# A change to a kernel

A Trainium2 kernel in Tile. Each change is traced through the code before it is run; then its result is given, and at the end why.

## The inputs

From the reference program:

~~~python
kernel_name = 'mk_conv_seq_d2_conv_nhwc256_111516'
def setup_inputs(seed: int = 0):
    np.random.seed(seed)
    _w = jnp.asarray
    def _rec_inputs():
        import jax
        import jax.numpy as jnp
        _gk = jax.random.key(seed)
        x = -0.0005207 + 1.001 * jax.random.normal(jax.random.fold_in(_gk, 1), (8, 32, 32, 256), jnp.float32)
        return x
    x = _rec_inputs()
    def _L0_conv_setup():
        import jax, jax.numpy as jnp
        import numpy as np
        N_CHANNELS = 256
        N_HEADS = 4
        key = jax.random.key(seed)
        k_x, k_qkv, k_out, k_b = jax.random.split(key, 4)
        C, h = (N_CHANNELS, N_HEADS)
        x = jax.random.normal(k_x, (8, 32, 32, C), dtype=jnp.float32)
        W_qkv = jax.random.normal(k_qkv, (C, h * C * 3), dtype=jnp.float32) * C ** (-0.5)
        W_out = jax.random.normal(k_out, (h * C, C), dtype=jnp.float32) * (h * C) ** (-0.5)
        b_out = jnp.zeros((C,), dtype=jnp.float32)
        return {'x': x, 'W_qkv': W_qkv, 'W_out': W_out, 'b_out': b_out}
    _L0_conv_all = _L0_conv_setup()
    _L0_conv_in = {k: v for k, v in _L0_conv_all.items() if k in ('W_qkv', 'W_out', 'b_out', )}
    del _L0_conv_all
    def _L1_conv_setup():
        import jax, jax.numpy as jnp
        import numpy as np
        key = jax.random.key(seed)
        ks = jax.random.split(key, 8)
        B, H, W, C = (4, 64, 64, 256)
        Ck = C // 8
        x = jax.random.normal(ks[0], (B, H, W, C), dtype=jnp.float32)
        Wf = jax.random.normal(ks[1], (C, Ck), dtype=jnp.float32) * (1.0 / np.sqrt(C))
        Wg = jax.random.normal(ks[2], (C, Ck), dtype=jnp.float32) * (1.0 / np.sqrt(C))
        Wh = jax.random.normal(ks[3], (C, C), dtype=jnp.float32) * (1.0 / np.sqrt(C))
        bf = jnp.zeros((Ck,), dtype=jnp.float32)
        bg = jnp.zeros((Ck,), dtype=jnp.float32)
        bh = jnp.zeros((C,), dtype=jnp.float32)
        gamma = jax.random.normal(ks[4], (), dtype=jnp.float32) * 0.1
        return {'x': x, 'Wf': Wf, 'bf': bf, 'Wg': Wg, 'bg': bg, 'Wh': Wh, 'bh': bh, 'gamma': gamma}
    _L1_conv_all = _L1_conv_setup()
    _L1_conv_in = {k: v for k, v in _L1_conv_all.items() if k in ('Wf', 'bf', 'Wg', 'bg', 'Wh', 'bh', 'gamma', )}
    del _L1_conv_all
    return {
        "x": x,
        "L0_conv_W_qkv": _L0_conv_in["W_qkv"],
        "L0_conv_W_out": _L0_conv_in["W_out"],
        "L0_conv_b_out": _L0_conv_in["b_out"],
        "L1_conv_Wf": _L1_conv_in["Wf"],
        "L1_conv_bf": _L1_conv_in["bf"],
        "L1_conv_Wg": _L1_conv_in["Wg"],
        "L1_conv_bg": _L1_conv_in["bg"],
        "L1_conv_Wh": _L1_conv_in["Wh"],
        "L1_conv_bh": _L1_conv_in["bh"],
        "L1_conv_gamma": _L1_conv_in["gamma"],
    }
~~~

## The kernel

This version passes the check below. Parts that the changes do not touch are left out, as marked.

~~~python
from contextlib import ExitStack
from functools import partial
import concourse.bass as bass
import concourse.tile as tile
from concourse import mybir
from concourse.bass import ts
from concourse import bass_isa
from concourse._compat import with_exitstack
F32 = mybir.dt.float32
AF = mybir.ActivationFunctionType
ALU = mybir.AluOpType
AX = mybir.AxisListType
PSUM = bass.MemoryType.PSUM
P = 128
@with_exitstack
def kernel_body(
    ctx: ExitStack,
    tc: tile.TileContext,
    x: bass.AP,
    w_qkv: bass.AP,
    w_out: bass.AP,
    b_out: bass.AP,
# ... lines 23 to 30 left out
):
    nc = tc.nc
    B, H, W, C = x.shape
    N = H * W
    HEADS = w_qkv.shape[1] // (3 * C)
    CK = w_f.shape[1]
    CC = C // P
    NT = N // P
    NB = 512
    NBLK = N // NB
    HT = NB // P
    HB = NB // 2
    HN = N // 2
    CV = C + 4
    SCALE = C ** (-0.5)
    SUM_LOW, SUM_HIGH = N / 8.0, N * 8.0
    x_v = x.rearrange("b h w c -> b (h w) c").rearrange("b (k p t) c -> b p k (t c)", p=P, t=HT)
    out_v = out.rearrange("b h w c -> b (h w) c").rearrange("b (k p t) c -> b p k (t c)", p=P, t=HT)
    const = ctx.enter_context(tc.tile_pool(name="const", bufs=1))
    pools = {}
    def open_pools(stack, name, sizes):
        made = {}
        for tag, bufs in sizes.items():
            psum = tag.startswith("ps")
            key = (tag if psum else "sb", bufs)
            if key not in made:
                more = dict(space=PSUM) if psum else {}
                made[key] = stack.enter_context(
                    tc.tile_pool(name=f"{name}_{key[0]}{bufs}", bufs=bufs, **more)
                )
            pools[tag] = made[key]
    def tile_of(tag, shape, name):
        return pools[tag].tile(shape, F32, tag=tag, name=name)
    rows, rows1 = {}, {}
    def load_x(b, parts=1):
        t = tile_of("rows", [P, NT, C], f"x_{b}")
        n = HT // parts
        for k in range(NBLK):
            for i in range(parts):
                nc.sync.dma_start(
                    t[:, k * HT + i * n : k * HT + (i + 1) * n, :].rearrange("p t c -> p (t c)"),
                    x_v[b][:, k, ts(i, n * C)],
                )
        rows[b] = t
    def identity():
        Q = 32
        t = const.tile([P, P], F32, tag="ident", name="ident")
        col = const.tile([P, Q], F32, tag="col", name="col")
        row = const.tile([P, Q], F32, tag="row", name="row")
        nc.vector.memset(col[:, 0:1], 0.0)
        w = 1
        while w < Q:
            nc.vector.tensor_scalar(col[:, w : 2 * w], col[:, :w], float(w), None, ALU.add)
            w *= 2
        nc.vector.transpose(row, col)
        nc.vector.memset(t, 0.0)
        for k in range(P // Q):
            r = ts(k, Q)
            nc.vector.tensor_tensor(t[r, r], col[r], row[r], ALU.is_equal)
        return t
    wqkv_v = w_qkv.rearrange("(cc p) d -> p cc d", p=P)
    wout_v = w_out.rearrange("(k p) c -> p k c", p=P)
    wh_sb = const.tile([P, CC, C], F32, tag="wh", name="wh_sb")
    wfg_sb = const.tile([P, CC, P], F32, tag="wfg", name="wfg_sb")
    bout_sb = const.tile([P, CC], F32, tag="bout", name="bout_sb")
    bfg_sb = const.tile([P, 1], F32, tag="bfg", name="bfg_sb")
    bh_sb = const.tile([P, C], F32, tag="bh", name="bh_sb")
    gamma_sb = const.tile([P, 1], F32, tag="gamma", name="gamma_sb")
    check = const.tile([P, NB], F32, tag="check", name="check")
    def load_rest():
        with nc.allow_non_contiguous_dma(reason="small bias vectors, loaded once"):
            nc.sync.dma_start(bout_sb, b_out.rearrange("(e p) -> p e", p=P))
            for r in range(P // CK):
                w, bias = (w_f, b_f) if r < P // CK // 2 else (w_g, b_g)
                nc.sync.dma_start(
                    wfg_sb[:, :, ts(r, CK)], w.rearrange("(cc p) k -> p cc k", p=P)
                )
                nc.sync.dma_start(bfg_sb[ts(r, CK), :], bias.unsqueeze(1))
            nc.sync.dma_start(wh_sb, w_h.rearrange("(cc p) d -> p cc d", p=P))
            nc.sync.dma_start(bh_sb, b_h.partition_broadcast(P))
            nc.sync.dma_start(gamma_sb, gamma.partition_broadcast(P))
    def copy_on(i, dst, src):
        if i % 2 == 0:
            nc.vector.tensor_copy(dst, src)
        else:
            nc.scalar.copy(dst, src)
    folded = {}
    weights = {}
    wblocks = {}
    def load_weights(h, tag):
        nw = CC * 3 * C
        t = tile_of(tag, [P, nw + CC * C], f"w_{h}")
        w = t[:, :nw].rearrange("p (c d) -> p c d", c=CC)
        wo = t[:, nw:].rearrange("p (c d) -> p c d", c=CC)
        nc.sync.dma_start(w, wqkv_v[:, :, ts(h, 3 * C)])
        nc.sync.dma_start(wo, wout_v[:, ts(h, CC), :])
        weights[h] = w, wo
    def sum_a(sums, a11, a12, a21, a22):
        tt = nc.vector.tensor_tensor
        s1, s2, s3, s4 = sums
# ... lines 131 to 135 left out
        ]
    def sum_b(sums, b11, b12, b21, b22):
        tt = nc.vector.tensor_tensor
        t1, t2, t3, t4 = sums
        return [
            partial(tt, t3, b22, b12, ALU.subtract),
            partial(tt, t1, b12, b11, ALU.subtract),
            partial(tt, t2, b22, t1, ALU.subtract),
            partial(tt, t4, b21, t2, ALU.subtract),
        ]
    def a_operands(blocks, sums):
        a11, a12, a21, a22 = blocks
        s1, s2, s3, s4 = sums
        return dict(zip((1, 2, 3, 4, 5, 6, 7), (a11, a12, s4, a22, s1, s2, s3)))
    def b_operands(blocks, sums):
        b11, b12, b21, b22 = blocks
        t1, t2, t3, t4 = sums
        return dict(zip((1, 2, 3, 4, 5, 6, 7), (b11, b21, b22, t4, t1, t2, t3)))
    def seven(name, width, parts, matmuls, outs, tags, copy, after=None):
        banks, sbs = {}, {}
        w = width // parts
        def bank(k):
            banks[k] = tile_of("ps", [P, NB], f"ps{k}_{name}")[:, :width]
        def product(k, number, first=False):
            for n, (i, lhsT, rhs) in enumerate(matmuls(number)):
                nc.tensor.matmul(
# ... lines 162 to 168 left out
        def scratch(k):
            sbs[k] = tile_of(tags[k], [P, width], f"{k}_{name}")
            return sbs[k]
        def shaped(ap):
            return ap.rearrange("p (k i) -> p k i", k=parts)
        def add(dst, k, other):
            nc.vector.tensor_tensor(dst, shaped(banks[k]), shaped(other), ALU.add)
        def one():
            for k, number in (("x", 1), ("y", 6), ("z", 5)):
                bank(k)
                product(k, number, True)
            nc.scalar.copy(scratch("e"), banks["x"])
            add(shaped(scratch("u")), "y", sbs["e"])
        def two():
            product("x", 2)
            product("y", 7)
            copy(outs["11"](), shaped(banks["x"]))
            add(shaped(scratch("v")), "y", sbs["e"])
            add(outs["22"](), "z", sbs["v"])
        def three():
            product("y", 4)
            product("z", 3)
            add(outs["21"](), "y", sbs["e"])
            add(outs["12"](), "z", sbs["u"])
            if after is not None:
                after()
        return [one, two, three]
    WIDE = dict(e="e", u="u", v="w")
    NARROW = dict(e="eh", u="uh", v="wh")
    def fold_weights(h):
        wT, hold = [], []
        folded[h] = []
        def turn(i, what):
            w, _ = weights[h]
            pt = tile_of("psm", [P, NB], f"pw{what}_{h}")
            for d in range(CC):
                for c in range(CC):
                    nc.tensor.transpose(
                        pt[:, d * C + c * P : d * C + (c + 1) * P],
                        w[:, c, i * C + d * P : i * C + (d + 1) * P],
                        ident,
                    )
            if i != 1:
                hold.append(tile_of(("m1", None, "y")[i], [P, N], f"w{what}T_{h}"))
            t = hold[-1][:, ts(i % 2, NB)]
            copy_on(i, t, pt)
            wT.append(t.rearrange("p (d c) -> p d c", d=CC))
        def multiply(i, what):
            wqT, wkT, wvT = wT
            pm = tile_of("psm", [P, NB], f"p{what}_{h}")
            for c in range(CC):
                for d in range(CC):
                    nc.tensor.matmul(
                        pm[:, ts(c, C)],
                        lhsT=(wqT, wvT)[i][:, d, ts(c, P)],
                        rhs=wkT[:, d, :] if i == 0 else weights[h][1][:, d, :],
                        start=(d == 0),
                        stop=(d == CC - 1),
                    )
            t = const.tile([P, CC, C], F32, tag=f"{what}{h}", name=f"{what}{h}")
            copy_on(i, t.rearrange("p c e -> p (c e)"), pm)
            folded[h].append(t)
            if i == 0:
                t4 = const.tile([P, 4, P], F32, tag=f"wt{h}", name=f"wt{h}")
                sums = [t4[:, k, :] for k in range(4)]
                blocks = [t[:, c, ts(e, P)] for c in range(CC) for e in range(CC)]
                run(sum_b(sums, *blocks))
                wblocks[h] = b_operands(blocks, sums)
        tasks = [partial(turn, i, what) for i, what in enumerate(("q", "k", "v"))]
        tasks += [partial(multiply, i, what) for i, what in enumerate(("wqk", "wvo"))]
        return tasks
    xT_of, x1T_of, xblocks, vblocks = {}, {}, {}, {}
    def transpose_rows(b, src, dst, layer):
        def task(k, c):
            if b not in dst:
                dst[b] = tile_of("xT", [P, CC, N], f"x{layer}T_{b}")
            pt = tile_of("psm", [P, NB], f"px{layer}_{b}_{k}_{c}")
            for t in range(HT):
                nc.tensor.transpose(
                    pt[:, ts(t, P)], src[b][:, k * HT + t, ts(c, P)], ident
                )
            copy_on(c, dst[b][:, c, ts(k, NB)], pt)
        return [partial(task, k, c) for k in range(NBLK) for c in range(CC)]
    def key_sums(b):
        made = {}
        def piece(i):
            if i == 0:
                xT = xT_of[b]
                t = tile_of("v", [P, 4, HN], f"xs_{b}")
                sums = [t[:, k, :] for k in range(4)]
                blocks = [xT[:, c, ts(k, HN)] for k in range(2) for c in range(CC)]
                made["l"] = sum_a(sums, *blocks)
                xblocks[b] = a_operands(blocks, sums)
            made["l"][i]()
        return [partial(piece, i) for i in range(4)]
    def value_sums(b):
        made = {}
        def piece(i):
            if i == 0:
                r = rows[b]
                t = tile_of("xt", [P, 3, NT // 2, P], f"xt_{b}")
                blocks = [r[:, ts(j, NT // 2), ts(c, P)] for j in range(2) for c in range(CC)]
                sums = [blocks[1]] + [t[:, k] for k in range(3)]
                made["l"] = sum_b(sums, *blocks)
                vblocks[b] = b_operands(blocks, sums)
            made["l"][i]()
        return [partial(piece, i) for i in range(4)]
    def project_T(name, w, width, src, evacuate):
        def task(k, d):
            m = min(P, width - d * P)
            pm = tile_of("psm", [P, NB], f"pm_{name}_{d}_{k}")
            for c in range(CC):
                nc.tensor.matmul(
                    pm[:m],
                    lhsT=w()[:, c, d * P : d * P + m],
                    rhs=src()[:, c, ts(k, NB)],
                    start=(c == 0),
                    stop=(c == CC - 1),
                )
            evacuate(d, k, pm[:m])
        return [
            partial(task, k, d) for k in range(NBLK) for d in range((width + P - 1) // P)
        ]
    def project_rows(name, w, src, evacuate):
        def task(t2):
            pm = tile_of("psm", [P, NB], f"pr_{name}_{t2}")
            for j in range(2):
                for c in range(CC):
                    nc.tensor.matmul(
                        pm[:, ts(j, C)],
                        lhsT=src()[:, c, ts(2 * t2 + j, P)],
                        rhs=w()[:, c, :],
                        start=(c == 0),
                        stop=(c == CC - 1),
                    )
            evacuate(t2, pm.rearrange("p (t c) -> p t c", c=C))
        return [partial(task, t2) for t2 in range(NT // 2)]
    def values_tile(name):
        v = tile_of("v", [P, NT, CV], name)
        nc.gpsimd.memset(v[:, :, C : C + 1], 1.0)
        return v
    class Layer0:
        def __init__(self, b, h):
            self.b, self.h, self.name = b, h, f"{b}_{h}"
            self.p, self.y, self.r = {}, {}, {}
        def queries(self):
            b, h = self.b, self.h
            def quarter(d, k):
                if d == 0 and k == 0:
                    self.q = tile_of("q", [P, CC, N], f"q_{self.name}")
                return self.q[:, d, ts(k, HN)].unsqueeze(1)
            def after():
                t = tile_of("qs", [P, 3, NBLK, HB], f"qs_{self.name}")
                q = self.q.rearrange("p c (k e i) -> p c e k i", k=NBLK, e=2)
                blocks = [q[:, c, e] for c in range(CC) for e in range(2)]
                sums = [blocks[1]] + [t[:, k] for k in range(3)]
                self.pieces = sum_b(sums, *blocks)
                self.blocks = b_operands(blocks, sums)
            def piece(k):
                self.pieces[k]()
            return seven(
                f"q_{self.name}", NB, 1,
                lambda number: [(0, wblocks[h][number], xblocks[b][number])],
                {
                    "11": lambda: quarter(0, 0), "12": lambda: quarter(1, 0),
                    "21": lambda: quarter(0, 1), "22": lambda: quarter(1, 1),
                },
                WIDE, nc.scalar.copy, after,
            ), [partial(piece, k) for k in range(4)]
        def scores(self, blk):
            half = NT // 2
            exp = partial(nc.scalar.activation, func=AF.Exp, scale=SCALE)
            tasks = []
            def p():
                if blk not in self.p:
                    self.p[blk] = tile_of("s", [P, NT, NB], f"p_{self.name}_{blk}")
                return self.p[blk]
            for g in range(0, half, 2):
                def out(j, e, g=g):
                    return p()[:, j * half + g : j * half + g + 2, ts(e, HB)]
                def after(g=g, out=out):
                    both = p()[:, half + g : half + g + 2, :]
                    exp(both, both)
                    exp(out(0, 1), out(0, 1))
                tasks += seven(
                    f"{self.name}_{blk}_{g}", NB, 2,
                    lambda number, g=g: [
                        (i, xblocks[self.b][number][:, ts(g + i, P)],
                         self.blocks[number][:, blk, :])
                        for i in range(2)
                    ],
                    {
                        "11": partial(out, 0, 0), "12": partial(out, 0, 1),
                        "21": partial(out, 1, 0), "22": partial(out, 1, 1),
                    },
                    WIDE, exp, after,
                )
            return tasks
        def sums(self, blk):
            n = f"{self.name}_{blk}"
            tt = nc.vector.tensor_tensor
            made = {}
            def start():
                half = NT // 2
                p = self.p[blk]
                blocks = [p[:, ts(j, half), ts(e, HB)] for e in range(2) for j in range(2)]
                t = tile_of("ss", [P, 2, half, HB], f"ss_{n}")
                s2 = tile_of("s2", [P, half, HB], f"s2_{n}")
                s3 = tile_of("s3", [P, half, HB], f"s3_{n}")
                sums = [t[:, 1], s2, s3, t[:, 0]]
                self.pblocks = a_operands(blocks, sums)
                made["t"], made["l"] = t, sum_a(sums, *blocks)
            def piece(i):
                if i == 0:
                    start()
                made["l"][i]()
            def first():
                t = made["t"]
                made["m"] = m = tile_of("m0", [P, 2, 2, HB], f"m_{n}")
                tt(m, t[:, :, 0:2, :], t[:, :, 2:4, :], ALU.add)
            def second():
                m = made["m"]
                made["r"] = r = tile_of("rs", [P, 2, HB], f"rs_{n}")
                tt(r, m[:, :, 0, :], m[:, :, 1, :], ALU.add)
                tt(r[:, 0, :], r[:, 0, :], r[:, 1, :], ALU.add)
                self.r[blk] = t = tile_of("rb", [P, NB], f"rb_{n}")
                nc.gpsimd.partition_all_reduce(
                    t, r.rearrange("p e i -> p (e i)"), P, bass_isa.ReduceOp.add
                )
            return [partial(piece, i) for i in range(4)] + [first, second]
        def invert(self, blk):
            r = self.r[blk]
            nc.vector.reciprocal(r, r)
            k = (self.b * HEADS + self.h) * NBLK + blk
            nc.sync.dma_start(check[k : k + 1, :], r[0:1, :])
        def products(self, blk):
            def out(c, e):
                if blk not in self.y:
                    self.y[blk] = tile_of("y", [P, CC, NB], f"y_{self.name}_{blk}")
                return self.y[blk][:, c, ts(e, HB)].unsqueeze(1)
            return seven(
                f"y_{self.name}_{blk}", HB, 1,
                lambda number: [
                    (0, vblocks[self.b][number][:, j, :], self.pblocks[number][:, j, :])
                    for j in range(NT // 2)
                ],
                {
                    "11": partial(out, 0, 0), "12": partial(out, 1, 0),
                    "21": partial(out, 0, 1), "22": partial(out, 1, 1),
                },
                NARROW, nc.scalar.copy,
            )
        def divide(self, blk):
            y = self.y[blk]
            nc.vector.tensor_tensor(
                y, y, self.r[blk].unsqueeze(1).broadcast_to([P, CC, NB]), ALU.mult
            )
        def project(self, blk):
            b = self.b
            def task(e):
                if b not in x1T_of:
                    x1T_of[b] = tile_of("xT", [P, CC, N], f"x1T_{b}")
                pm = tile_of("psm", [P, NB], f"po_{self.name}_{blk}_{e}")
                for c in range(CC):
                    nc.tensor.matmul(
                        pm,
                        lhsT=folded[self.h][1][:, c, ts(e, P)],
                        rhs=self.y[blk][:, c, :],
                        start=(c == 0),
                        stop=(c == CC - 1),
                    )
                acc = x1T_of[b][:, e, ts(blk, NB)]
                if self.h == 0:
                    nc.vector.scalar_tensor_tensor(
                        acc, pm, bout_sb[:, e : e + 1], xT_of[b][:, e, ts(blk, NB)],
                        ALU.add, ALU.add,
                    )
                else:
                    nc.vector.tensor_tensor(acc, acc, pm, ALU.add)
            return [partial(task, e) for e in range(CC)]
    class Layer1:
        scale = 1.0
        def __init__(self, b):
            self.b, self.name = b, f"{b}_l1"
            self.s = {}
        def store_fg(self, d, k, pm):
            low, high, n = slice(0, P // 2), slice(P // 2, P), ts(k, NB)
            for dst, own, other in ((self.f, low, high), (self.g, high, low)):
                nc.scalar.activation(dst[own, n], pm[own], AF.Identity, bias=bfg_sb[own])
                nc.vector.tensor_copy(dst[other, n], dst[own, n])
        def turn_back(self):
            b = self.b
            def task(t2):
                if t2 == 0:
                    rows1[b] = tile_of("rows", [P, NT, C], f"x1_{b}")
                pt = tile_of("psm", [P, NB], f"pt_{b}_{t2}")
                for j in range(2):
                    for c in range(CC):
                        nc.tensor.transpose(
                            pt[:, j * C + c * P : j * C + (c + 1) * P],
                            x1T_of[b][:, c, ts(2 * t2 + j, P)],
                            ident,
                        )
                nc.scalar.copy(
                    rows1[b][:, 2 * t2 : 2 * t2 + 2, :].rearrange("p t c -> p (t c)"), pt
                )
            return [partial(task, t2) for t2 in range(NT // 2)]
        def queries(self):
            b = self.b
            def start():
                t = tile_of("q", [P, 2, N], f"fg_{b}")
                self.f, self.g = t[:, 0, :], t[:, 1, :]
            return [start] + project_T(
                f"fg_{b}", lambda: wfg_sb, P, lambda: x1T_of[b], self.store_fg
            )
        def values(self):
            def start():
                self.v = values_tile(f"v_{self.name}")
            return [start] + project_rows(
                f"v_{self.name}", lambda: wh_sb, lambda: x1T_of[self.b],
                lambda t2, pm: nc.vector.scalar_tensor_tensor(
                    self.v[:, 2 * t2 : 2 * t2 + 2, :C], pm, gamma_sb,
                    bh_sb.unsqueeze(1).broadcast_to([P, 2, C]), ALU.mult, ALU.add,
                ),
            )
        def scores(self, blk):
            n = f"{self.name}_{blk}"
            four = P // CK
            soft = Softmax(self, blk)
            def task(j0):
                pms = []
                for r in range(four):
                    pm = tile_of("ps", [P, NB], f"ps_{n}_{j0 + r}")
                    nc.tensor.matmul(
                        pm,
                        lhsT=self.f[ts(r, CK), ts(j0 + r, P)],
                        rhs=self.g[ts(r, CK), ts(blk, NB)],
                        start=True,
                        stop=True,
                    )
                    pms.append(pm)
                for r, pm in enumerate(pms):
                    nc.scalar.copy(soft.tile()[:, j0 + r, :], pm)
                soft.have([(j0, j0 + 2), (j0 + 2, j0 + four)])
            return [partial(task, j0) for j0 in range(0, NT, four)], soft.pieces()
        def products(self, blk):
            return row_products(self, blk, rows1)
        def done(self, blk, ti):
            r = rows1[self.b]
            if self.b == B - 1 and blk == NBLK - 1:
# ... lines 519 to 523 left out
    class Softmax:
        def __init__(self, a, blk):
            self.a, self.blk, self.n = a, blk, f"{a.name}_{blk}"
            self.m = []
        def tile(self):
            if self.blk not in self.a.s:
                self.a.s[self.blk] = tile_of("s", [P, NT, NB], f"s_{self.n}")
            return self.a.s[self.blk]
        def have(self, pairs):
            s, m, n = self.tile(), self.m, self.n
            t = tile_of(f"m{len(m)}", [P, 2, NB], f"m{len(m)}_{n}")
            nc.vector.tensor_tensor(t, *[s[:, lo:hi, :] for lo, hi in pairs], ALU.max)
            m.append(t)
            if len(m) < 2:
                return
            nc.vector.tensor_tensor(m[0], m[0], m[1], ALU.max)
            smax = tile_of("rs", [P, NB], f"smax_{n}")
            nc.vector.tensor_tensor(smax, m[0][:, 0, :], m[0][:, 1, :], ALU.max)
            self.cmax = tile_of("rb", [P, NB], f"cmax_{n}")
            nc.gpsimd.partition_all_reduce(self.cmax, smax, P, bass_isa.ReduceOp.max)
        def pieces(self):
            def piece(k):
                q = NT // 4
                parts = [self.tile()[:, ts(i, q), :] for i in range(4)]
                if k < 4:
                    nc.vector.tensor_tensor(
                        parts[k], parts[k],
                        self.cmax.unsqueeze(1).broadcast_to([P, q, NB]), ALU.subtract,
                    )
                if k > 0:
                    nc.scalar.activation(
                        parts[k - 1], parts[k - 1], AF.Exp, scale=self.a.scale
                    )
            return [partial(piece, k) for k in range(5)]
    def row_products(a, blk, acc_rows):
        def task(ti):
            p, v = a.s[blk], a.v
            pm = tile_of("ps", [P, NB], f"pa_{a.name}_{blk}_{ti}")
            for j in range(NT):
                nc.tensor.matmul(
                    pm[:, : C + 1],
                    lhsT=p[:, j, ts(ti, P)],
                    rhs=v[:, j, : C + 1],
                    start=(j == 0),
                    stop=(j == NT - 1),
                )
            r = tile_of("r", [P, 1], f"r_{a.name}_{blk}_{ti}")
            nc.vector.reciprocal(r, pm[:, C : C + 1])
            acc = acc_rows[a.b][:, blk * HT + ti, :]
            nc.vector.scalar_tensor_tensor(acc, pm[:, :C], r, acc, ALU.mult, ALU.add)
            a.done(blk, ti)
        return [partial(task, ti) for ti in range(HT)]
    def run(*lists):
        for l in lists:
            for t in l:
                t()
    def weave(*lists):
        at = [
            (lo + (hi - lo) * (i + 0.5) / len(l), k, t)
            for k, (l, lo, hi) in enumerate(lists) for i, t in enumerate(l)
        ]
        for _, _, t in sorted(at, key=lambda x: x[:2]):
            t()
    fast = ExitStack()
    open_pools(fast, "f", dict(
        s=2, rows=2, xT=3, v=2, q=2, qs=2, xt=1, ss=1, s2=1, s3=1, m0=1, m1=1, rs=1, rb=2,
        y=1, e=2, u=2, w=2, eh=2, uh=2, wh=2, r=8, ps=6, psm=2,
    ))
    fast.enter_context(tc.manual_schedule(
        engines={mybir.EngineType.PE, mybir.EngineType.DVE, mybir.EngineType.Activation}
    ))
    load_x(0, 2)
    ident = identity()
    load_weights(0, "s")
    load_weights(1, "rows")
    load_weights(2, "v")
    load_weights(3, "s")
    load_rest()
    steps = []
    for b in range(B):
        units = [Layer0(b, h) for h in range(HEADS)] + ([Layer1(b - 1)] if b > 0 else [])
        steps += [(u, blk) for u in units for blk in range(NBLK)]
    final = Layer1(B - 1)
    first = steps[0][0]
    queries, qsums = first.queries()
    run(transpose_rows(0, rows, xT_of, 0), fold_weights(0), key_sums(0), queries, qsums)
    nc.vector.tensor_scalar(bh_sb, bh_sb, gamma_sb, None, ALU.mult)
    nc.vector.memset(check, 1.0 / N)
    run(value_sums(0))
    def is_l0(s):
        return s is not None and isinstance(s[0], Layer0)
    def step(k):
        return steps[k] if 0 <= k < len(steps) else None
    for i, (a, blk) in enumerate(steps):
        l0 = isinstance(a, Layer0)
        one, two, nxt = step(i - 1), step(i - 2), step(i + 1)
        lists = []
        if l0:
            lists.append((a.scores(blk), 0, 1))
            if a.h == 1 and blk == 0 and a.b + 1 < B:
                load_x(a.b + 1)
        else:
            tasks, pieces = a.scores(blk)
            lists.append((tasks, 0.02, 0.3))
            lists.append((pieces, 0.4, 1))
        if is_l0(one):
            u, k = one
            lists.append((u.sums(k), 0.08, 0.4))
            lists.append(([partial(u.invert, k)], 0.6, 0.7))
            lists.append((u.products(k), 0.42, 1.0))
        elif one is not None:
            lists.append((one[0].products(one[1]), 0.3, 1))
        if is_l0(two):
            u, k = two
            lists.append(([partial(u.divide, k)], 0, 0.04))
            lists.append((u.project(k), 0.05, 0.4))
        if i == 0:
            lists.append((fold_weights(1) + fold_weights(2) + fold_weights(3), 0, 1))
        if is_l0(nxt) and blk == NBLK - 1:
            queries, qsums = nxt[0].queries()
            lists.append((queries, 0.07, 0.39))
            lists.append((qsums, 0.45, 0.95))
        change = l0 and a.h == HEADS - 1
        if (change and a.b == 0 or not l0) and blk == 0 and a.b + (1 if l0 else 2) < B:
            b = a.b + (1 if l0 else 2)
            lists.append((transpose_rows(b, rows, xT_of, 0), 0.02, 0.35))
            lists.append((key_sums(b), 0.5, 0.8))
        if l0 and a.h == 0 and blk == 1 and a.b > 0:
            lists.append((value_sums(a.b), 0, 0.3))
        if change and blk == 1 and a.b > 0:
            lists.append((nxt[0].queries(), 0.05, 0.4))
        if not l0 and blk == 0:
            lists.append((a.values(), 0.1, 0.9))
        if not l0 and blk == 1:
            lists.append((a.turn_back(), 0, 0.25))
            if nxt is None:
                lists.append((final.queries(), 0.45, 1))
        weave(*lists)
    (s0, p0), (s1, p1) = final.scores(0), final.scores(1)
    prod, own, back = steps[-1][0].products(1), final.values(), final.turn_back()
    run(own[:1], s0[:1], prod[:1], s0[1:], own[1:2], prod[1:2])
    weave((own[2:] + prod[2:] + back, 0, 1), (s1, 0, 1), (p0, 0, 1))
    weave((final.products(0), 0, 1), (p1, 0, 1))
    run(final.products(1))
    good = tile_of("rs", [P, NB], "good")
    nc.vector.tensor_scalar(good, check, 1.0 / SUM_HIGH, None, ALU.is_ge)
    nc.vector.scalar_tensor_tensor(good, check, 1.0 / SUM_LOW, good, ALU.is_le, ALU.mult)
    count = const.tile([P, 1], F32, tag="count", name="count")
    nc.vector.tensor_reduce(count, good, op=ALU.add, axis=AX.X)
    total = const.tile([P, 1], F32, tag="total", name="total")
    nc.gpsimd.partition_all_reduce(total, count, P, bass_isa.ReduceOp.add)
    flag = const.tile([P, 1], mybir.dt.int32, tag="flag", name="flag")
    nc.vector.tensor_scalar(flag, total, P * NB - 0.5, None, ALU.is_lt)
    fast.close()
    bad = nc.values_load(flag[0:1, 0:1], min_val=0, max_val=1)
    class General0:
        scale = SCALE
        def __init__(self, b, h):
            self.b, self.h, self.name = b, h, f"g{b}_{h}"
            self.s = {}
        def store_q(self, d, k, pm):
            nc.scalar.copy(self.q[:, d, ts(k, NB)], pm)
        def head(self):
            self.q = tile_of("q", [P, CC, N], f"q_{self.name}")
# ... lines 688 to 691 left out
            self.v = values_tile(f"v_{self.name}")
            run(project_rows(
                f"v_{self.name}", lambda: folded[self.h][1], lambda: xT_of[self.b],
                self.store_v,
            ))
        def store_v(self, t2, pm):
            v = self.v[:, 2 * t2 : 2 * t2 + 2, :C]
            if self.h == 0:
                nc.vector.tensor_tensor(
                    v, pm, bias.unsqueeze(1).broadcast_to([P, 2, C]), ALU.add
                )
            else:
                nc.vector.tensor_copy(v, pm)
        def scores(self, blk):
            soft = Softmax(self, blk)
            def task(j0):
                for j in range(j0, j0 + 4):
                    pm = tile_of("ps", [P, NB], f"ps_{self.name}_{blk}_{j}")
                    for c in range(CC):
                        nc.tensor.matmul(
                            pm,
                            lhsT=xT_of[self.b][:, c, ts(j, P)],
                            rhs=self.q[:, c, ts(blk, NB)],
                            start=(c == 0),
                            stop=(c == CC - 1),
                        )
                    nc.scalar.copy(soft.tile()[:, j, :], pm)
                soft.have([(j0, j0 + 2), (j0 + 2, j0 + 4)])
            return [partial(task, j0) for j0 in range(0, NT, 4)], soft.pieces()
        def done(self, blk, ti):
            pass
    with tc.If(bad > 0), ExitStack() as general:
        open_pools(general, "g", dict(
            s=2, rows=2, xT=2, v=2, q=2, m0=1, m1=1, rs=1, rb=2, r=8, bias=1, ps=6, psm=2,
        ))
        for d in (rows, rows1, xT_of, x1T_of):
            d.clear()
        bias = tile_of("bias", [P, C], "bias")
        with nc.allow_non_contiguous_dma(reason="a bias vector, loaded once"):
            nc.sync.dma_start(bias, b_out.partition_broadcast(P))
        for b in range(B):
            load_x(b)
            rows1[b] = rows[b]
            run(transpose_rows(b, rows, xT_of, "g0"))
            for h in range(HEADS):
                a = General0(b, h)
                a.head()
                for blk in range(NBLK):
                    run(*a.scores(blk), row_products(a, blk, rows))
            run(transpose_rows(b, rows, x1T_of, "g1"))
            a = Layer1(b)
            a.name = f"g{b}_l1"
# ... lines 744 to 746 left out
_INS = [
# ... lines 748 to 752 left out
_OUTS = [((8, 32, 32, 256), "float32")]
def kernel(**inputs):
# ... lines 755 to 761 left out
    for name in _INS:
        a = _np.ascontiguousarray(inputs[name])
        arrays[f"in_{name}_dram"] = a
        args.append(nc.dram_tensor(f"in_{name}_dram", a.shape, _mybir.dt.from_np(a.dtype), kind="ExternalInput").ap())
    for i, (shape, dtype) in enumerate(_OUTS):
        dt = _mybir.dt.from_np(_np.dtype(dtype))
        args.append(nc.dram_tensor(f"out_{i}_dram", shape, dt, kind="ExternalOutput").ap())
# ... lines 769 to 774 left out
~~~

## The check

Each version is built for the chip and then run in the instruction-level simulator with its race detector on. The run must end, and the outputs must be finite and agree with the reference within bounds. A version can fail by a data race, a semaphore race, a deadlock, NaN or inf, wrong values, a read of memory that it has not written, or a refusal by the build. The simulator fills memory that was never written with NaN and refuses most reads of bytes that still belong to an earlier tile. Tile gives a tile its slot at its first write; tiles of one tag take their slots in the order in which the code first writes them, while other ready work may be reordered; a deadlock over slots is found when the kernel is built. The race detector takes semaphore waits and drains, with what follows from them, as order. Queue order serves between TensorE's matmuls and transposes, except in the row-tile case below; on another engine it does not order a compute instruction's write after an earlier compute instruction's read, whatever the distance. It also counts as data races, when nothing orders them, two engines on one PSUM bank and 32-partition quadrant, reads included; two matmuls from different row tiles of one tiling mode into one bank and quadrant; and two Pool instructions in which different Q7 cores both read or both write the same 16 partitions, the cores being counted from each operand's start partition. A wait on an engine's compute instruction covers its earlier compute instructions. Most reads of SBUF or PSUM bytes last written under another tensor's name are refused, padding included.

## Change 1, to the kernel above

~~~diff
--- before.py
+++ after.py
@@ -51,10 +51,10 @@
     def open_pools(stack, name, sizes):
         made = {}
         for tag, bufs in sizes.items():
-            psum = tag.startswith("ps")
-            key = (tag if psum else "sb", bufs)
+            space = PSUM if tag.startswith("ps") else bass.MemoryType.DRAM if tag == "line" else None
+            key = (tag if space else "sb", bufs)
             if key not in made:
-                more = dict(space=PSUM) if psum else {}
+                more = dict(space=space) if space else {}
                 made[key] = stack.enter_context(
                     tc.tile_pool(name=f"{name}_{key[0]}{bufs}", bufs=bufs, **more)
                 )
@@ -92,14 +92,14 @@
     wout_v = w_out.rearrange("(k p) c -> p k c", p=P)
     wh_sb = const.tile([P, CC, C], F32, tag="wh", name="wh_sb")
     wfg_sb = const.tile([P, CC, P], F32, tag="wfg", name="wfg_sb")
-    bout_sb = const.tile([P, CC], F32, tag="bout", name="bout_sb")
+    bout_sb = const.tile([P, C], F32, tag="bout", name="bout_sb")
     bfg_sb = const.tile([P, 1], F32, tag="bfg", name="bfg_sb")
     bh_sb = const.tile([P, C], F32, tag="bh", name="bh_sb")
     gamma_sb = const.tile([P, 1], F32, tag="gamma", name="gamma_sb")
-    check = const.tile([P, NB], F32, tag="check", name="check")
+    inverse = const.tile([P, B * HEADS * NBLK * HT], F32, tag="inverse", name="inverse")
     def load_rest():
         with nc.allow_non_contiguous_dma(reason="small bias vectors, loaded once"):
-            nc.sync.dma_start(bout_sb, b_out.rearrange("(e p) -> p e", p=P))
+            nc.sync.dma_start(bout_sb, b_out.partition_broadcast(P))
             for r in range(P // CK):
                 w, bias = (w_f, b_f) if r < P // CK // 2 else (w_g, b_g)
                 nc.sync.dma_start(
@@ -194,7 +194,7 @@
                 after()
         return [one, two, three]
     WIDE = dict(e="e", u="u", v="w")
-    NARROW = dict(e="eh", u="uh", v="wh")
+    NARROW = dict(e="eh", u="uh", v="w")
     def fold_weights(h):
         wT, hold = [], []
         folded[h] = []
@@ -209,7 +209,7 @@
                         ident,
                     )
             if i != 1:
-                hold.append(tile_of(("m1", None, "y")[i], [P, N], f"w{what}T_{h}"))
+                hold.append(tile_of("y", [P, N], f"w{what}T_{h}"))
             t = hold[-1][:, ts(i % 2, NB)]
             copy_on(i, t, pt)
             wT.append(t.rearrange("p (d c) -> p d c", d=CC))
@@ -247,7 +247,7 @@
                 nc.tensor.transpose(
                     pt[:, ts(t, P)], src[b][:, k * HT + t, ts(c, P)], ident
                 )
-            copy_on(c, dst[b][:, c, ts(k, NB)], pt)
+            nc.scalar.copy(dst[b][:, c, ts(k, NB)], pt)
         return [partial(task, k, c) for k in range(NBLK) for c in range(CC)]
     def key_sums(b):
         made = {}
@@ -266,13 +266,22 @@
         def piece(i):
             if i == 0:
                 r = rows[b]
-                t = tile_of("xt", [P, 3, NT // 2, P], f"xt_{b}")
+                t = tile_of("xt", [P, 4, NT // 2, P], f"xt_{b}")
                 blocks = [r[:, ts(j, NT // 2), ts(c, P)] for j in range(2) for c in range(CC)]
-                sums = [blocks[1]] + [t[:, k] for k in range(3)]
+                sums = [t[:, k] for k in range(4)]
                 made["l"] = sum_b(sums, *blocks)
                 vblocks[b] = b_operands(blocks, sums)
             made["l"][i]()
         return [partial(piece, i) for i in range(4)]
+    def residual(b):
+        def piece(i):
+            if i == 0:
+                rows1[b] = tile_of("rows", [P, NT, C], f"x1_{b}")
+            nc.vector.tensor_tensor(
+                rows1[b][:, ts(i, 2), :], rows[b][:, ts(i, 2), :],
+                bout_sb.unsqueeze(1).broadcast_to([P, 2, C]), ALU.add,
+            )
+        return [partial(piece, i) for i in range(NT // 2)]
     def project_T(name, w, width, src, evacuate):
         def task(k, d):
             m = min(P, width - d * P)
@@ -311,6 +320,7 @@
         def __init__(self, b, h):
             self.b, self.h, self.name = b, h, f"{b}_{h}"
             self.p, self.y, self.r = {}, {}, {}
+            self.first = (b * HEADS + h) * NBLK * HT
         def queries(self):
             b, h = self.b, self.h
             def quarter(d, k):
@@ -388,19 +398,22 @@
                 tt(m, t[:, :, 0:2, :], t[:, :, 2:4, :], ALU.add)
             def second():
                 m = made["m"]
-                made["r"] = r = tile_of("rs", [P, 2, HB], f"rs_{n}")
+                r = tile_of("rs", [P, 2, HB], f"rs_{n}")
                 tt(r, m[:, :, 0, :], m[:, :, 1, :], ALU.add)
                 tt(r[:, 0, :], r[:, 0, :], r[:, 1, :], ALU.add)
-                self.r[blk] = t = tile_of("rb", [P, NB], f"rb_{n}")
+                t = tile_of("rb", [P, NB], f"rb_{n}")
                 nc.gpsimd.partition_all_reduce(
                     t, r.rearrange("p e i -> p (e i)"), P, bass_isa.ReduceOp.add
                 )
-            return [partial(piece, i) for i in range(4)] + [first, second]
+                line = tile_of("line", [1, NB], f"line_{n}")
+                nc.sync.dma_start(line, t[0:1, :])
+                self.r[blk] = st = tile_of("st", [P, HT], f"st_{n}")
+                with nc.allow_non_contiguous_dma(reason="a row of sums turns into columns"):
+                    nc.sync.dma_start(st, line.rearrange("o (t p) -> p (o t)", p=P))
+            return [partial(piece, i) for i in range(4)], [first, second]
         def invert(self, blk):
-            r = self.r[blk]
-            nc.vector.reciprocal(r, r)
-            k = (self.b * HEADS + self.h) * NBLK + blk
-            nc.sync.dma_start(check[k : k + 1, :], r[0:1, :])
+            n = self.first + blk * HT
+            nc.vector.reciprocal(inverse[:, n : n + HT], self.r[blk])
         def products(self, blk):
             def out(c, e):
                 if blk not in self.y:
@@ -418,34 +431,27 @@
                 },
                 NARROW, nc.scalar.copy,
             )
-        def divide(self, blk):
-            y = self.y[blk]
-            nc.vector.tensor_tensor(
-                y, y, self.r[blk].unsqueeze(1).broadcast_to([P, CC, NB]), ALU.mult
-            )
         def project(self, blk):
             b = self.b
-            def task(e):
-                if b not in x1T_of:
-                    x1T_of[b] = tile_of("xT", [P, CC, N], f"x1T_{b}")
-                pm = tile_of("psm", [P, NB], f"po_{self.name}_{blk}_{e}")
-                for c in range(CC):
-                    nc.tensor.matmul(
-                        pm,
-                        lhsT=folded[self.h][1][:, c, ts(e, P)],
-                        rhs=self.y[blk][:, c, :],
-                        start=(c == 0),
-                        stop=(c == CC - 1),
+            def task(t2):
+                pm = tile_of("psm", [P, NB], f"po_{self.name}_{blk}_{t2}")
+                for j in range(2):
+                    for c in range(CC):
+                        nc.tensor.matmul(
+                            pm[:, ts(j, C)],
+                            lhsT=self.y[blk][:, c, ts(2 * t2 + j, P)],
+                            rhs=folded[self.h][1][:, c, :],
+                            start=(c == 0),
+                            stop=(c == CC - 1),
+                        )
+                for j in range(2):
+                    ti = 2 * t2 + j
+                    n = self.first + blk * HT + ti
+                    acc = rows1[b][:, blk * HT + ti, :]
+                    nc.vector.scalar_tensor_tensor(
+                        acc, pm[:, ts(j, C)], inverse[:, n : n + 1], acc, ALU.mult, ALU.add
                     )
-                acc = x1T_of[b][:, e, ts(blk, NB)]
-                if self.h == 0:
-                    nc.vector.scalar_tensor_tensor(
-                        acc, pm, bout_sb[:, e : e + 1], xT_of[b][:, e, ts(blk, NB)],
-                        ALU.add, ALU.add,
-                    )
-                else:
-                    nc.vector.tensor_tensor(acc, acc, pm, ALU.add)
-            return [partial(task, e) for e in range(CC)]
+            return [partial(task, t2) for t2 in range(HT // 2)]
     class Layer1:
         scale = 1.0
         def __init__(self, b):
@@ -456,23 +462,6 @@
             for dst, own, other in ((self.f, low, high), (self.g, high, low)):
                 nc.scalar.activation(dst[own, n], pm[own], AF.Identity, bias=bfg_sb[own])
                 nc.vector.tensor_copy(dst[other, n], dst[own, n])
-        def turn_back(self):
-            b = self.b
-            def task(t2):
-                if t2 == 0:
-                    rows1[b] = tile_of("rows", [P, NT, C], f"x1_{b}")
-                pt = tile_of("psm", [P, NB], f"pt_{b}_{t2}")
-                for j in range(2):
-                    for c in range(CC):
-                        nc.tensor.transpose(
-                            pt[:, j * C + c * P : j * C + (c + 1) * P],
-                            x1T_of[b][:, c, ts(2 * t2 + j, P)],
-                            ident,
-                        )
-                nc.scalar.copy(
-                    rows1[b][:, 2 * t2 : 2 * t2 + 2, :].rearrange("p t c -> p (t c)"), pt
-                )
-            return [partial(task, t2) for t2 in range(NT // 2)]
         def queries(self):
             b = self.b
             def start():
@@ -531,7 +520,7 @@
             return self.a.s[self.blk]
         def have(self, pairs):
             s, m, n = self.tile(), self.m, self.n
-            t = tile_of(f"m{len(m)}", [P, 2, NB], f"m{len(m)}_{n}")
+            t = tile_of(("m0", "y")[len(m)], [P, 2, NB], f"m{len(m)}_{n}")
             nc.vector.tensor_tensor(t, *[s[:, lo:hi, :] for lo, hi in pairs], ALU.max)
             m.append(t)
             if len(m) < 2:
@@ -586,8 +575,8 @@
             t()
     fast = ExitStack()
     open_pools(fast, "f", dict(
-        s=2, rows=2, xT=3, v=2, q=2, qs=2, xt=1, ss=1, s2=1, s3=1, m0=1, m1=1, rs=1, rb=2,
-        y=1, e=2, u=2, w=2, eh=2, uh=2, wh=2, r=8, ps=6, psm=2,
+        s=2, rows=4, xT=2, v=2, q=2, qs=2, xt=1, ss=1, s2=1, s3=1, m0=1, rs=1, rb=1,
+        y=2, e=2, u=2, w=1, eh=1, uh=1, st=2, r=8, line=4, ps=6, psm=2,
     ))
     fast.enter_context(tc.manual_schedule(
         engines={mybir.EngineType.PE, mybir.EngineType.DVE, mybir.EngineType.Activation}
@@ -608,7 +597,6 @@
     queries, qsums = first.queries()
     run(transpose_rows(0, rows, xT_of, 0), fold_weights(0), key_sums(0), queries, qsums)
     nc.vector.tensor_scalar(bh_sb, bh_sb, gamma_sb, None, ALU.mult)
-    nc.vector.memset(check, 1.0 / N)
     run(value_sums(0))
     def is_l0(s):
         return s is not None and isinstance(s[0], Layer0)
@@ -620,23 +608,29 @@
         lists = []
         if l0:
             lists.append((a.scores(blk), 0, 1))
-            if a.h == 1 and blk == 0 and a.b + 1 < B:
+            if a.h == 2 and blk == 0 and a.b + 1 < B:
                 load_x(a.b + 1)
+            if a.h == 0 and blk == 1:
+                lists.append((residual(a.b), 0.3, 1))
+                if a.b > 0:
+                    lists.append((value_sums(a.b), 0, 0.3))
         else:
             tasks, pieces = a.scores(blk)
             lists.append((tasks, 0.02, 0.3))
             lists.append((pieces, 0.4, 1))
         if is_l0(one):
             u, k = one
-            lists.append((u.sums(k), 0.08, 0.4))
-            lists.append(([partial(u.invert, k)], 0.6, 0.7))
-            lists.append((u.products(k), 0.42, 1.0))
+            sums, keys = u.sums(k)
+            lists.append((sums[:2], 0.08, 0.32))
+            lists.append((sums[2:], 0.4, 0.7))
+            lists.append((keys, 0.7, 0.95))
+            lists.append((u.products(k), 0.4, 1.0))
         elif one is not None:
             lists.append((one[0].products(one[1]), 0.3, 1))
         if is_l0(two):
             u, k = two
-            lists.append(([partial(u.divide, k)], 0, 0.04))
-            lists.append((u.project(k), 0.05, 0.4))
+            lists.append(([partial(u.invert, k)], 0.34, 0.36))
+            lists.append((u.project(k), 0.4, 0.8))
         if i == 0:
             lists.append((fold_weights(1) + fold_weights(2) + fold_weights(3), 0, 1))
         if is_l0(nxt) and blk == NBLK - 1:
@@ -648,32 +642,36 @@
             b = a.b + (1 if l0 else 2)
             lists.append((transpose_rows(b, rows, xT_of, 0), 0.02, 0.35))
             lists.append((key_sums(b), 0.5, 0.8))
-        if l0 and a.h == 0 and blk == 1 and a.b > 0:
-            lists.append((value_sums(a.b), 0, 0.3))
-        if change and blk == 1 and a.b > 0:
-            lists.append((nxt[0].queries(), 0.05, 0.4))
+        if change and a.b > 0:
+            if blk == 0:
+                lists.append((transpose_rows(a.b - 1, rows1, x1T_of, 1), 0.02, 0.4))
+            else:
+                lists.append((nxt[0].queries(), 0.05, 0.4))
         if not l0 and blk == 0:
             lists.append((a.values(), 0.1, 0.9))
-        if not l0 and blk == 1:
-            lists.append((a.turn_back(), 0, 0.25))
-            if nxt is None:
-                lists.append((final.queries(), 0.45, 1))
+        if nxt is None:
+            lists.append((transpose_rows(B - 1, rows1, x1T_of, 1), 0.82, 0.9))
+            lists.append((final.queries(), 0.9, 1))
         weave(*lists)
+    count = const.tile([P, 1], F32, tag="count", name="count")
+    total = const.tile([P, 1], F32, tag="total", name="total")
+    flag = const.tile([P, 1], mybir.dt.int32, tag="flag", name="flag")
+    def judge():
+        n = inverse.shape[1]
+        good = tile_of("rs", [P, n], "good")
+        nc.vector.tensor_scalar(good, inverse, 1.0 / SUM_HIGH, None, ALU.is_ge)
+        nc.vector.scalar_tensor_tensor(good, inverse, 1.0 / SUM_LOW, good, ALU.is_le, ALU.mult)
+        nc.vector.tensor_reduce(count, good, op=ALU.add, axis=AX.X)
+        nc.gpsimd.partition_all_reduce(total, count, P, bass_isa.ReduceOp.add)
+    def decide():
+        n = inverse.shape[1]
+        nc.vector.tensor_scalar(flag, total, P * n - 0.5, None, ALU.is_lt)
     (s0, p0), (s1, p1) = final.scores(0), final.scores(1)
-    prod, own, back = steps[-1][0].products(1), final.values(), final.turn_back()
-    run(own[:1], s0[:1], prod[:1], s0[1:], own[1:2], prod[1:2])
-    weave((own[2:] + prod[2:] + back, 0, 1), (s1, 0, 1), (p0, 0, 1))
-    weave((final.products(0), 0, 1), (p1, 0, 1))
+    prod, own = steps[-1][0].products(1), final.values()
+    run(own[:1], s0[:1], prod[:1], s0[1:], prod[1:2])
+    weave((prod[2:] + own[1:], 0, 1), (s1, 0.3, 0.9), (p0, 0.1, 1))
+    weave((final.products(0), 0, 1), (p1, 0, 0.9), ([judge, decide], 0.9, 1))
     run(final.products(1))
-    good = tile_of("rs", [P, NB], "good")
-    nc.vector.tensor_scalar(good, check, 1.0 / SUM_HIGH, None, ALU.is_ge)
-    nc.vector.scalar_tensor_tensor(good, check, 1.0 / SUM_LOW, good, ALU.is_le, ALU.mult)
-    count = const.tile([P, 1], F32, tag="count", name="count")
-    nc.vector.tensor_reduce(count, good, op=ALU.add, axis=AX.X)
-    total = const.tile([P, 1], F32, tag="total", name="total")
-    nc.gpsimd.partition_all_reduce(total, count, P, bass_isa.ReduceOp.add)
-    flag = const.tile([P, 1], mybir.dt.int32, tag="flag", name="flag")
-    nc.vector.tensor_scalar(flag, total, P * NB - 0.5, None, ALU.is_lt)
     fast.close()
     bad = nc.values_load(flag[0:1, 0:1], min_val=0, max_val=1)
     class General0:
@@ -698,7 +696,7 @@
             v = self.v[:, 2 * t2 : 2 * t2 + 2, :C]
             if self.h == 0:
                 nc.vector.tensor_tensor(
-                    v, pm, bias.unsqueeze(1).broadcast_to([P, 2, C]), ALU.add
+                    v, pm, bout_sb.unsqueeze(1).broadcast_to([P, 2, C]), ALU.add
                 )
             else:
                 nc.vector.tensor_copy(v, pm)
@@ -722,13 +720,10 @@
             pass
     with tc.If(bad > 0), ExitStack() as general:
         open_pools(general, "g", dict(
-            s=2, rows=2, xT=2, v=2, q=2, m0=1, m1=1, rs=1, rb=2, r=8, bias=1, ps=6, psm=2,
+            s=2, rows=2, xT=2, v=2, q=2, m0=1, y=1, rs=1, rb=2, r=8, ps=6, psm=2,
         ))
         for d in (rows, rows1, xT_of, x1T_of):
             d.clear()
-        bias = tile_of("bias", [P, C], "bias")
-        with nc.allow_non_contiguous_dma(reason="a bias vector, loaded once"):
-            nc.sync.dma_start(bias, b_out.partition_broadcast(P))
         for b in range(B):
             load_x(b)
             rows1[b] = rows[b]
~~~

### Trace

1. Hunks in order.
 - `open_pools`: tag `line` gets a DRAM pool.
 - Constants: `bout_sb` becomes [P, C], loaded by broadcast; `check` gives way to `inverse` [P, 256].
 - `NARROW` v goes to tag `w`; both fold buffers go to `y`.
 - `transpose_rows` evacuates on ScalarE only.
 - `value_sums`: `xt` has four planes. `residual` is new and makes `rows1`.
 - `sums`: split in two lists, `rb` → `line` → `st`. `invert` writes four columns of `inverse`.
 - `divide` and `turn_back` go; `project` writes rows into `rows1`.
 - Softmax's second maximum uses `y`.
 - Pool counts: rows 4, xT 2, rb 1, y 2, w/eh/uh 1, st 2, line 4; m1 and wh removed.
 - Main loop, tail, `judge`/`decide`, and the general path's bias and pools.

2. Space, in bytes per partition with small tiles at 32. Pools: s 32768, rows 32768, xT 16384, v 2·8320=16640, q 16384, qs 12288, xt 8192, ss 8192, s2+s3 8192, m0 4096, rs 2048, rb 2048, y 8192, e+u 8192, w 2048, eh+uh 2048, st 64, r 256: 180800. Constants: ident 512, col+row 256, wh 2048, wfg 1024, bout 1024, bh 1024, inverse 1024, folded and wt 4·6144=24576, five small ones 160: 31648. The total is 212448, against about 212,800. It fits by about 400 bytes. PSUM stays 6+2 banks.

3. `rows`, 4 slots. Write order: x_0, w_1, x1_0, x_1, x1_1, x_2, x1_2, x_3 and so on. Does x1_1 (b1 h0 blk1, step 9) find x_0 free? The last reader of x_0 is products of b0 h3 blk1, at step 8. Free. x1_1 and x_2 take the slots of w_1, folded in step 0, and of x_0. x1_2 (step 19) can take that of x_1, read last in step 16, and x_3 that of x1_0, whose last use is L1(0) products blk1 at step 18 with its stores (`done` is partly left out). Each later pair repeats this.

4. `xT`, 2 slots: xT0, xT1, x1T0, xT2, x1T1, ... `project` no longer reads `xT_of`, so xT0 ends with b0's scores, well before x1T0 at b1 h3 blk0. xT2 at step 16 needs xT1, ended at step 15. x1T1 needs x1T0, last read by L1(0) values in step 16. At the end x1T7 needs xT7, already finished. No wait points forward.

5. Values: are raw rows intact for `residual`? `sums = [t[:, k] for k in range(4)]` no longer overwrites blocks[1], and `b_operands` uses only b11, b21, b22 and the sums. `residual` runs at h0 blk1; the first `project` into `rows1` comes one step later, at h1 blk0. `transpose_rows(a.b - 1, rows1, ...)` comes a batch later; for b=7 it sits at 0.82–0.9, after project at 0.5 and 0.7 in the last step. `final.queries()` follows at 0.9. The reads find complete rows.

6. Index mapping. `line` element t·128+p goes to st[p, t]. x_v puts token k·512+p·4+t in row [p, k·4+t], and transposition puts it in column k·512+t·128+p. `lhsT=self.y[blk][:, c, ts(2 * t2 + j, P)]` therefore gives partition p of row blk·HT+ti, and `inverse[:, n : n + 1]` is that row's reciprocal. The rhs `folded[h][1][:, c, :]` is the same matrix with operands swapped. For "o (t p) -> p (o t)", 4·128=512 merges exactly. The column is legal as a [P, 1] scalar, with only `pm` in PSUM.

7. Bank: j=1's start clears the has_written bits, not data, as the Trainium skill's PSUM page states; j=0's group is then complete. VectorE reads after all four matmuls under Tile's dependencies, so the halves survive.

8. Sum timing. Pieces lie at 0.14, 0.26, 0.475, 0.625; product tasks at 0.5, 0.7, 0.9. Task `one` needs s1 and s2. `sum_a` is partly left out, but s4 needs s2 in this recurrence, so s2 is at latest the third piece, 0.475. The first/second keys lie at 0.7625 and 0.8875, after every piece. `invert` at 0.35 of the next step precedes project at 0.5; both DMA hops are tile dependencies on tiles, so Tile waits for completion rather than queue order.

9. `rb`, 1 slot, step 16. cmax is written at 0.23; its last reader, softmax piece k=3, is at 0.82; the sums' `rb` comes at 0.8875. In the tail, cmax of block 0 is last read at 0.1+0.9·3.5/5=0.73, and the next cmax comes at 0.3+0.6·1.5/2=0.75. Both orders hold, narrowly. `m0` and `rs` end within their own tasks.

10. `y`, 2 slots. Ordinary step: y_k is made at step k+1 and consumed at k+2; y_{k+2} comes at k+3. Folding: each head uses two tiles, and each is consumed before it is needed again. Step 16: y13, y14, m1 (0.23), y15. m1 takes y13's slot, consumed in step 15. y15 takes y14's slot, but y14 is read by project at 0.5 and 0.7, and y15 is first written in products' `two`, at 0.7. Which is first? Products evaluates to 0.7, project to just above 0.7, so the write is coded before the last reader.

11. Does step 10 close a cycle? ScalarE's copy into y15 waits for TensorE's project t2=1. On TensorE ahead of that lie only `two`'s own products, whose banks were read in `one`. Its psm slot needs values' task at 0.5 evacuated by VectorE, coded earlier than any y15 write. VectorE's write of outs["22"] also waits, but no matmul before project t2=1 needs it. y14 has no VectorE reader left, `divide` being gone. TensorE proceeds, releases y14, and ScalarE continues: a stall, no cycle. The next m1 (step 17) needs whichever of the slots of y14 and of step 16's m1 y15 leaves, and both tiles end in step 16.

12. Scratch. `w` is written and read inside `two`; `eh` and `uh` end in `three`, and one products instance runs per step. One slot each suffices. The ps rotation of scores, queries and products keeps its relative order with tasks at 0.5/0.7/0.9.

13. `judge`: 64 inverts times 4 columns fill 256; the last, b7 h3 blk1, is `two` of the last step. `P * n - 0.5` matches the count. `good` fits `rs`. In the tail s1's first task (0.45) follows the last prod (0.25), freeing its `s` slot; all values are written before `final.products(0)`. The general path opens `y`, reads `bout_sb`, and no printed line still names `bias` or `m1`.

14. Weighing. No certain fault was found. The riskiest access is y15's first write in an L1 step, closed by y14's remaining reader sitting on TensorE with nothing before it depending on that write. The space margin of about 400 bytes is the second risk. The forecast is a pass.

Verdict before the run: it passes the check (chance of passing: 77 in 100).

### Result

The version passed the check. It also gave the right result on a Trainium2 chip.

## Why change 1 passed

A near version deadlocked:

~~~text
DeadlockException: Deadlock detected!
Tile s_7_l1_1_11848 (needed by I-11849, InstTensorCopy from kernel.py::500) is waiting for a slot of tag 's' of pool 'f_sb2' (bufs=2); all of that tag's slots are held by s_6_l1_1_11626, s_7_l1_0_11777.
Tile ps_7_l1_1_5_11887 (needed by I-11888, InstMatmult from kernel.py::491) is waiting for a slot of tag 'ps' of pool 'f_ps6' (bufs=6); all of that tag's slots are held by pa_6_l1_1_2_11871, ps_7_l1_1_0_11840, ps_7_l1_1_1_11842, ps_7_l1_1_2_11844, ps_7_l1_1_3_11846, ps_7_l1_1_4_11885.
If the tiles on a line above must be live at the same time, raise bufs= for their tag or give some of them another tag.
[cut]
~~~

From that version to this one:

~~~diff
--- before.py
+++ after.py
@@ -669,6 +669,6 @@
     (s0, p0), (s1, p1) = final.scores(0), final.scores(1)
     prod, own = steps[-1][0].products(1), final.values()
-    run(own[:1], s0[:1], prod[:1], s0[1:], own[1:2], prod[1:2])
-    weave((own[2:] + prod[2:], 0, 1), (s1, 0, 1), (p0, 0, 1))
+    run(own[:1], s0[:1], prod[:1], s0[1:], prod[1:2])
+    weave((prod[2:] + own[1:], 0, 1), (s1, 0.3, 0.9), (p0, 0.1, 1))
     weave((final.products(0), 0, 1), (p1, 0, 0.9), ([judge, decide], 0.9, 1))
     run(final.products(1))
~~~

The tightest place is the tail's `s` tag, with two slots. `s_7_l1_1` needs the slot of `s_6_l1_1`, which the four `prod` tasks read, and in-order TensorE must reach the last one.

In the near version `own[2:] + prod[2:]` put those last two at 0.7 and 0.9, with `s1` at 0.25 and 0.75. The first `s1` task takes four `ps` slots, and its ScalarE copies wait for the `s` slot, as I-11849 shows. `pa_6_l1_1_2` and `ps_7_l1_1_4` take the other two, and `ps_7_l1_1_5` finds none. The last `prod` task stands behind it, so `s_6_l1_1` is never released. Likely `pa_6_l1_1_2` stays held because its VectorE readers queue behind `soft.have` for the new `s` tile.

Here `(prod[2:] + own[1:], 0, 1), (s1, 0.3, 0.9)` gives `prod` at 0.083 and 0.25 and `s1` at 0.45 and 0.75: every reader is coded before the first new write. The rule, from the message and the code: the release must not stand behind a wait that needs it.

The kernel before the change also coded `s1` first, at 0.25, but with `back` in the list `prod` fell at 0.389 and 0.5, before the second `s1` task; four plus two `ps` slots sufficed.

The trace in hindsight. The forecast was right. Step 13 decided it: "s1's first task (0.45) follows the last prod (0.25)" is the order that the near version lacked, although the closing step ranked y15 and space as the main risks.
Step 9, "`m0` and `rs` end within their own tasks", is false for `m0`: `first` (0.7625) writes it and `second` (0.8875) reads it, and Softmax holds it from 0.09 to 0.23. These spans do not overlap.
Step 13, "no printed line still names `bias`", is false: `load_rest` has `w, bias =`; only the tile is gone.
Step 8 rested on the partly left-out `sum_a`. Step 10, "y15 takes y14's slot", does not follow: Tile allocates from the free slots, and m1's slot is free after its last read at 0.23, so y15 can take that one and the stall of step 11 need not occur. The order is safe either way. The build settles that the space suffices.

To carry over. When a tail is rewoven, compute each list's positions and check that the last reader of a full tag is coded before the next tile's writer, or that this reader is a matmul, that neither it nor any matmul before it depends on that write, and that the matmuls between them fit the free PSUM slots.
